# A change to a kernel

A Trainium2 kernel in raw Bass. Each change is traced through the code before it is run; then its result is given, and at the end why.

## The inputs

From the reference program:

~~~python
kernel_name = 'mk_conv_preact_d2_conv_nchw512_r2_f55387'
~~~

The reference program's inputs, by name, type and shape:

~~~text
x: float32 [16, 256, 32, 32]
L0_conv_conv_w: float32 [64, 256, 1, 1]
L0_conv_conv_b: float32 [64]
L0_conv_conv_k_w: float32 [1, 2, 1, 1]
L0_conv_conv_k_b: float32 [1]
L0_conv_conv_k2_w: float32 [1, 2, 1, 1]
L0_conv_conv_k2_b: float32 [1]
L0_conv_conv_kernel_w: float32 [25, 1, 1, 1]
L0_conv_conv_kernel_b: float32 [25]
L0_conv_conv_kernel2_w: float32 [9, 1, 1, 1]
L0_conv_conv_kernel2_b: float32 [9]
L0_conv_adap_bias: float32 [64]
L0_conv_atrous_bias: float32 [64]
L0_conv_fuse_w: float32 [256, 128, 1, 1]
L0_conv_fuse_b: float32 [256]
L1_conv_Wq: float32 [256, 256]
L1_conv_Wkv: float32 [512, 256]
L1_conv_Wout_w: float32 [256, 256]
L1_conv_Wout_b: float32 [256]
L1_conv_rel_h: float32 [31, 16]
L1_conv_rel_w: float32 [31, 16]
~~~

## The kernel

This version passes the check below. Parts that the changes do not touch are left out, as marked.

~~~python
from contextlib import ExitStack
import numpy as np
import concourse.bass as bass
from concourse import mybir
F32 = mybir.dt.float32
BF16 = mybir.dt.bfloat16
ALU = mybir.AluOpType
ACT = mybir.ActivationFunctionType
AX = mybir.AxisListType
N, C, H, W = 16, 256, 32, 32
HW = H * W
HALF = HW // 2
NC2 = C // 128
CM = 64
GROUP = 8
EPS = 1e-5
BATCH = 4
BATCHES = N // BATCH
LO, HI = slice(0, 64), slice(64, 128)
# ... lines 20 to 26 left out
GROUPS = 16
KROWS = 128
LEAD = 4
RUN = GROUPS * PLANE
COPY = RUN + LEAD
WCOL = 2 * 4 * 2 * 2
WIDE = WCOL * 2
WALL = GROUPS * WIDE
PALL = GROUPS * WCOL
WIN = 16
KEYS = WIN * WIN
IN0, IN1 = 8, 24
MORE, LESS = ((0, 0), (0, 1), (2, 1), (3, 1)), ((0, 0), (2, 1), (3, 1))
ACT_UNITS = [MORE, LESS, LESS, MORE]
# ... lines 41 to 47 stand in the diff
for _name, _n in (("gmat", 128), ("fw", 256), ("sel", KROWS), ("mask16", GROUPS), ("wk", WCOL), ("bk", WCOL),
                  ("on", WCOL), ("mask2", 2), ("mix", 6), ("cb", 1), ("yb", 1), ("fb", NC2), ("wb", NC2)):
    COLS[_name] = slice(_at, _at + _n)
    _at += _n
COLUMNS = _at
def build(nc, x, cw_t, columns, wkv, wout_t, out):
    with ExitStack() as ctx:
        def sb(name, shape, dt=F32):
            return ctx.enter_context(nc.sbuf_tensor(name, shape, dt))
        def pb(name, cols):
            return ctx.enter_context(nc.psum_tensor(name, [128, cols], F32))
        def sem(name):
            return ctx.enter_context(nc.semaphore(name))
        fd = nc.dram_tensor("fd", [N * IMG], F32)
        xs = sb("xs", [128, N * NC2 * HW])
        fc = [sb(f"fc{b}", [128, COPY]) for b in range(2)]
        reg = sb("reg", [128, 5216])
# ... lines 65 to 71 stand in the diff
        junkt = sb("junkt", [128, 1024])
        wsc = [junkt[:, 512 * b:512 * (b + 1)].rearrange("p (c j m) -> p c j m", c=NC2, j=BATCH) for b in range(2)]
        junks = sb("junks", [128, 1024])
        junk = [junks[:, 512 * b:512 * (b + 1)].bitcast(BF16) for b in range(2)]
        junkl = [wa[:, 512 * b:512 * (b + 1)].bitcast(BF16) for b in range(2)]
        pre = [sb(f"pre{b}", [128, PALL]) for b in range(2)]
        sv = sb("sv", [128, N * GROUPS * 2])
        at = sb("at", [128, NC2 * C])
        cst = sb("cst", [128, COLUMNS])
        cwt = sb("cw", [128, NC2 * 128])
        cw = cwt[:, :].rearrange("p (c m) -> p c m", c=NC2)
        gmat, fw, fb, wb, cb = (cst[:, COLS[k]] for k in ("gmat", "fw", "fb", "wb", "cb"))
# ... lines 84 to 97 stand in the diff
        gflat = small(16)
        gout = gflat.rearrange("p (j c s) -> p j c s", j=BATCH, c=NC2)
        vareps, rstds = small(8), [small(8) for _ in range(2)]
        gmr = small(8).rearrange("p (c j) -> p c j", c=NC2)
        fbias = small(4)
        gall, gsum, kdom, kab, kmean = small(N), small(1), small(2), small(2), small(2)
        s12 = small(32).rearrange("p (v n) -> p v n", v=2)
        dk = small(WCOL)[0:KROWS]
# ... lines 106 to 111 stand in the diff
        vec = small(4 * NC2 * N).rearrange("p (n c w) -> p n c w", n=N, c=NC2)
        bs = sb("bs", [128, 8 * NC2 * 9])
        l1 = cwt[:, :]
        mean4, l1v, e2, l1r = (l1[:, 8 * k:8 * k + 8] for k in range(4))
        w1 = l1[:, 32:80].rearrange("p (m a b) -> p m a b", a=2, b=3)
        cen = l1[:, 80:112].rearrange("p (m w) -> p m w", w=4)
        gnw = [l1[:, 112 + 32 * b:144 + 32 * b].rearrange("p (c j w) -> p c j w", c=NC2, j=BATCH) for b in range(2)]
# ... lines 119 to 128 stand in the diff
        s_store = sem("stored")
        s_dve, s_pool = sem("dve_step"), sem("pool_step")
        s_zero = sem("pads_zeroed")
        s_fcz = sem("copy_buffers_zeroed")
        s_xs = sem("x_sums_ready")
        s_gin, s_gout = sem("channel_stats_ready"), sem("group_stats_done")
        s_var, s_rstd = sem("variance_ready"), sem("rstd_ready")
        s_gmr, s_gm = sem("shift_ready"), sem("pixel_means_ready")
        s_wsc, s_pbias = sem("scaled_weights_ready"), sem("shift_product_done")
# ... lines 138 to 146 stand in the diff
        s_sq, s_bs = sem("squares_ready"), sem("block_sums_ready")
        s_acc, s_l1g, s_l1e = sem("channel_sums_ready"), sem("x1_group_sums_done"), sem("x1_group_stats_ready")
# ... lines 149 to 154 stand in the diff
            return ap.rearrange("p (r c) -> p r c", c=W)
        def inner_part(engine, n, c):
            img = image(plane(n, c))
            for b in range(2):
                rows = img[:, IN0 + 8 * b:IN0 + 8 * b + 8, IN0:IN1].rearrange("p r (b c) -> p r b c", b=2)
                add = vec[:, n, c, 2 * b:2 * b + 2].unsqueeze(1).unsqueeze(3)
                ins = engine.tensor_tensor(rows, rows, add.to_broadcast([128, 8, 2, 8]), ALU.add)
            return ins
        def wgroup(n, t, g, r):
            return wbuf[n % 2][64 * t:64 * t + 64, g * WIDE + r * 32:g * WIDE + (r + 1) * 32]
        def wchannel(n, c):
            return wbuf[n % 2][0:KROWS, :].rearrange("p (k o c) -> p k o c", o=16, c=2)[:, :, :, c]
        def taps_of(n):
            return pre[n % 2][0:KROWS, :].rearrange("p (k o) -> p k o", o=16)
        x_v = x.rearrange("n (c p) h w -> p (n c) (h w)", p=128)
        out_v = out.rearrange("n (c p) h w -> p (n c) (h w)", p=128)
# ... lines 171 to 188 stand in the diff
                                 slots[n // 2][m:m + 32, :].rearrange("p (h f) -> p h f", h=SPLIT)).then_inc(s_fw[n], 16)
            def copies(n):
                sp.wait_ge(s_fw[n], 32)
                if n >= 2:
                    sp.wait_ge(s_tap, n - 1)
                for k in range(3):
                    sp.dma_start(fc[n % 2][k:k + 125:4, LEAD - k:LEAD - k + RUN],
                                 bass.AP(fd, n * IMG, [[SET, 32], [1, RUN]])).then_inc(s_cp[n % 2], 16)
            def store_rows(n, r0, r1):
                src = xs[:, n * NC2 * HW:(n + 1) * NC2 * HW].rearrange("p (c f) -> p c f", c=NC2)
                sp.dma_start(out_v[:, n * NC2:(n + 1) * NC2, r0 * W:r1 * W],
                             src[:, :, r0 * W:r1 * W]).then_inc(s_store, 16)
            def outer(n):
                sp.wait_ge(s_add, 2 * n + 2 + (n == N - 1))
                store_rows(n, 0, IN0)
                store_rows(n, IN1, H)
            def whole(n):
                sp.wait_ge(s_inner, n + 1)
                store_rows(n, 0, H)
# ... lines 208 to 225 stand in the diff
                    whole(n - 6)
                if 10 <= n:
                    outer(n - 2)
# ... lines 229 to 235 left out
            sp.wait_ge(s_innerd, 2)
            store_rows(15, IN0, IN1)
            sp.wait_ge(s_inner, 15)
            sp.wait_ge(s_innera, 1)
            store_rows(14, IN0, IN1)
            sp.wait_ge(s_store, 16 * (8 + 3 * 8))
        @block.gpsimd
        def _(pool):
            steps = [0]
            def link(ins):
                steps[0] += 1
                ins.then_inc(s_pool, 1)
                pool.wait_ge(s_pool, steps[0])
            pool.memset(minus_half, -0.5)
            link(pool.memset(epsc, EPS))
            pool.memset(reg[:, 0:3 * FCH], 0.0).then_inc(s_zero, 1)
            pool.memset(own[:, :], 0.0).then_inc(s_zero, 1)
            def power(k):
                pool.wait_ge(s_var, k + 1)
                pool.tensor_tensor(rstds[k % 2], vareps, minus_half, ALU.pow).then_inc(s_rstd, 1)
# ... lines 256 to 262 stand in the diff
                    pool.wait_ge(s_fmm, 2 * (k - 1))
                r = rstds[k % 2].rearrange("p (j c) -> p j c", c=NC2)
                pool.tensor_tensor(wsc[k % 2], cw[:, :, 0:CM].unsqueeze(2).to_broadcast([128, NC2, BATCH, CM]),
                                   r.rearrange("p j c -> p c j").unsqueeze(3).to_broadcast([128, NC2, BATCH, CM]),
                                   ALU.mult).then_inc(s_wsc, 1)
            for k in range(BATCHES):
                power(k)
# ... lines 270 to 282 stand in the diff
                scale = sv[0:KROWS, n * 32:(n + 1) * 32].rearrange("p (g v) -> p g v", v=2)
                link(pool.tensor_tensor(dst, wkc.rearrange("p (k v) -> p k v", v=2).unsqueeze(1).to_broadcast(
                    [KROWS, GROUPS, 16, 2]), scale.unsqueeze(2).to_broadcast([KROWS, GROUPS, 16, 2]), ALU.mult))
                flat = pre[n % 2][0:KROWS, :].rearrange("p (g k) -> p g k", g=GROUPS)
                pool.tensor_tensor(flat, flat, dk.unsqueeze(1).to_broadcast([KROWS, GROUPS, WCOL]),
                                   ALU.add).then_inc(s_pre, 1)
            def channel_sums(k):
                i0, i1 = CHAINS[k]
                cols = slice(NC2 * i0, NC2 * i1)
                pool.wait_ge(s_add, 2 * i1)
                pool.tensor_tensor(accq[:, 0, cols].rearrange("p (n c) -> p n c", c=NC2),
                                   raw[:, cols].rearrange("p (n c) -> p n c", c=NC2),
                                   nwk.unsqueeze(1).to_broadcast([128, i1 - i0, NC2]), ALU.add).then_inc(s_acc, 1)
            def window_sums(k):
                i0, i1 = CHAINS[k]
                m = NC2 * (i1 - i0)
                cols = slice(NC2 * i0, NC2 * i1)
# ... lines 300 to 309 left out
            def window_means(k):
# ... lines 311 to 320 left out
                pool.tensor_tensor(gnw[k % 2].rearrange("p c j w -> p j c w")[:, js],
                                   cen[:, 0:m].rearrange("p (j c) w -> p j c w", c=NC2),
                                   l1r[:, 0:m].rearrange("p (j c) -> p j c", c=NC2).unsqueeze(3).to_broadcast(
                                       [128, i1 - i0, NC2, 4]), ALU.mult).then_inc(s_gnw, 1)
# ... lines 325 to 345 left out
            pool.wait_ge(s_var, 5)
# ... lines 347 to 351 left out
        def _(act):
            act.dma_start(cst[:, :], columns).then_inc(s_const, 16)
            act.dma_start(cw, cw_t.rearrange("(c p) m -> p c m", p=128)).then_inc(s_cw, 16)
            def x_sums(k, u):
                j, c = ACT_UNITS[k][u]
                n = k * BATCH + j
# ... lines 358 to 370 stand in the diff
                if q == 0:
                    act.wait_ge(s_zero, 2)
# ... lines 373 to 388 stand in the diff
                    ins = act.activation(dst[:, 0:2, col, 4 * h + 1:4 * h + 5, 1:17], src[:, 2:4, col], ACT.Relu,
                                         bias=bias)
# ... lines 391 to 400 stand in the diff
                    ins = act.activation(wchannel(n, c), taps_of(n), ACT.Relu, scale=mask2[:, c:c + 1])
                ins.then_inc(s_w, 1)
            def inner_vectors(k):
                i0, i1 = CHAINS[k]
                act.wait_ge(s_vec, k + 1)
                src = px[:, 64:96].rearrange("p (c j w) -> p c j w", c=NC2, j=BATCH)[:, :, 0:i1 - i0]
                act.activation(vec[:, i0:i1].rearrange("p n c w -> p c n w"), src, ACT.Copy).then_inc(s_vev, 1)
            def squares(n):
                for c in range(NC2):
# ... lines 410 to 413 left out
                    if m == NC2 * N - 1:
                        inner_vectors(3)
                        for h, total in enumerate((accq[:, 1, m:m + 1], acch[:, 1:2])):
                            act.wait_ge(s_add, m + 1 + h)
                            cols = slice(h * HALF, (h + 1) * HALF)
# ... lines 419 to 423 left out
            def group_stats(k):
# ... lines 425 to 428 left out
                act.activation(mean4[:, 0:m], px[:, 0:m], ACT.Copy, scale=KEYS / HW)
                act.activation(l1v[:, 0:m], px[:, 0:m], ACT.Square, scale=1.0 / HW)
                act.activation(e2[:, 0:m], px[:, 8:8 + m], ACT.Identity, scale=1.0 / HW,
                               bias=epsc).then_inc(s_l1e, 1)
            for u in range(4):
                x_sums(0, u)
            for u in range(3):
                x_sums(1, u)
            store_f(0)
            x_sums(2, 0)
# ... lines 439 to 460 stand in the diff
                    if n == when + 1:
                        inner_vectors(k)
                squares(n - 1)
# ... lines 464 to 467 left out
            for b in range(4):
                block = image(plane(14, 0))[:, IN0 + 8 * (b // 2):IN0 + 8 * (b // 2) + 8, IN0 + 8 * (b % 2):IN0 + 8 * (b % 2) + 8]
                ins = act.activation(block, block, ACT.Identity, bias=vec[:, 14, 0, b:b + 1])
            ins.then_inc(s_innera, 1)
        @block.vector
        def _(dve):
            steps = [0]
            def link(ins):
                steps[0] += 1
# ... lines 477 to 526 stand in the diff
                dve.wait_ge(s_cw, 16)
                dve.tensor_scalar(nwb, wb, -1.0, None, ALU.mult)
                dve.tensor_scalar(nwk, wb, -float(HW), None, ALU.mult)
# ... lines 530 to 536 stand in the diff
                    ins = dve.tensor_scalar(dk[:, v::2], onc[:, v::2], mixv[0:KROWS, 3 * v + 2:3 * v + 3], None, ALU.mult)
                link(ins)
                for v in range(2):
                    ins = dve.scalar_tensor_tensor(out=dk[:, v::2], in0=bkc[:, v::2], scalar=kab[0:KROWS, v:v + 1],
                                                   in1=dk[:, v::2], op0=ALU.mult, op1=ALU.add)
                link(ins)
            constants()
            for k in range(BATCHES):
# ... lines 545 to 587 stand in the diff
                if n == 0:
                    dve.wait_ge(s_fw[0], 32)
                    dve.wait_ge(s_fw[1], 32)
                else:
                    dve.wait_ge(s_y2, n)
                dve.transpose(yt[:, t * HALF:(t + 1) * HALF], pt[t]).then_inc(s_t1, 1)
            def order_image(n):
                dve.wait_ge(s_t1, 2 * n + 2)
                if n < 2:
                    for q in range(2, 6):
                        dve.wait_ge(s_fw[q], 32)
                else:
                    dve.wait_ge(s_fuse, 2 * (n - 2) + 2)
                src = yt.rearrange("p (s k q m) -> p k q s m", s=8, k=4, m=4)
                dst = y2[n % 2].rearrange("p (k a r u s) -> p k r s a u", k=4, a=2, r=4, s=2)
                for k in range(4):
                    ins = dve.transpose(dst[:, k], src[:, k])
                ins.then_inc(s_y2, 1)
            def add(n, c):
                m = NC2 * n + c
                dve.wait_ge(s_fuse, m + 1)
                dve.scalar_tensor_tensor(out=plane(n, c), in0=pf[c][:, :], scalar=fb[:, c:c + 1], in1=plane(n, c),
                                         op0=ALU.add, op1=ALU.add, accum_out=raw[:, m:m + 1]).then_inc(s_add, 1)
            def block_sums(n, c):
                m = NC2 * n + c
                dve.wait_ge(s_add, m + 1)
                src = image(plane(n, c))[:, 4:28, 4:28].rearrange("p (a r) (b c) -> p a b r c", a=3, b=3)
                if n >= 8:
                    dve.wait_ge(s_gnw, 1 if n < 12 else 2)
                dve.reduce_sum(bs[:, 9 * (m % 16):9 * (m % 16) + 9].rearrange("p (a b) -> p a b", a=3), src, AX.XY).then_inc(s_bs, 1)
            for n in range(N):
                transpose_half(n, 0)
# ... lines 620 to 625 stand in the diff
                    add(n - 1, 1)
                    block_sums(n - 1, 0)
            add(N - 1, 0)
            last = NC2 * N - 1
            for h, total in enumerate((raw[:, last:last + 1], acch[:, 0:1])):
                cols = slice(h * HALF, (h + 1) * HALF)
                dve.wait_ge(s_fuse, last + 1 + h)
                dve.scalar_tensor_tensor(out=plane(N - 1, 1)[:, cols], in0=pf[1][:, cols], scalar=fb[:, 1:2],
                                         in1=plane(N - 1, 1)[:, cols], op0=ALU.add, op1=ALU.add,
                                         accum_out=total).then_inc(s_add, 1)
            dve.wait_ge(s_add, last + 2)
            cols = slice(NC2 * CHAINS[-1][0], NC2 * N)
            dve.tensor_tensor(accq[:, 0, cols].rearrange("p (n c) -> p n c", c=NC2),
                              raw[:, cols].rearrange("p (n c) -> p n c", c=NC2),
                              nwk.unsqueeze(1).to_broadcast([128, 2, NC2]), ALU.add).then_inc(s_acc, 1)
# ... lines 641 to 650 left out
            dve.tensor_tensor(l1v[:, 0:4], e2[:, 0:4], l1v[:, 0:4], ALU.subtract).then_inc(s_var, 1)
            c3 = cen[:, 0:4].rearrange("p (j c) w -> p j c w", c=NC2)
            link(dve.tensor_tensor(c3, c3, nwk4.unsqueeze(1).unsqueeze(3).to_broadcast([128, 2, NC2, 4]), ALU.add))
            link(dve.tensor_tensor(cen[:, 0:4], cen[:, 0:4], mean4[:, 0:4].unsqueeze(2).to_broadcast([128, 4, 4]),
                                   ALU.subtract))
            dve.wait_ge(s_rstd, 5)
            dve.wait_ge(s_vec, 3)
            dve.tensor_tensor(gnw[0].rearrange("p c j w -> p j c w")[:, 0:2], c3,
                              l1r[:, 0:4].rearrange("p (j c) -> p j c", c=NC2).unsqueeze(3).to_broadcast(
                                  [128, 2, NC2, 4]), ALU.mult).then_inc(s_gnw, 1)
# ... lines 661 to 663 left out
        @block.tensor
        def _(pe):
            pe.wait_ge(s_const, 16)
# ... lines 667 to 684 stand in the diff
                            mm = pe.matmul(fbank[q][parts, h * HALF:(h + 1) * HALF], wsc[k % 2][:, c, 2 * p + m, :],
                                           plane(2 * q + m, c)[:, h * HALF:(h + 1) * HALF],
                                           start=(c == 0), stop=(c == NC2 - 1))
                if halves[-1]:
                    mm.then_inc(s_fmm, 1)
            groups(0)
            shifts(0)
            f_pair(0)
            f_pair(1, (0,))
            groups(1)
            f_pair(1, (1,))
            shifts(1)
            f_pair(2)
            f_pair(3, (0,))
            groups(2)
            f_pair(3, (1,))
# ... lines 701 to 750 stand in the diff
                                g = 4 * s + j
                                o = LEAD + g * PLANE + r * PITCH
                                rhs = fc[n % 2][64 * t:64 * t + 64, o:o + 8 * PITCH].rearrange(
                                    "p (k w) -> p k w", w=PITCH)[:, :, 0:16]
                                mm = pe.matmul(pt[t][32 * j:32 * j + 32, 128 * s:128 * s + 128],
                                               wgroup(n, t, g, r), rhs, start=(r == 0), stop=(r == 1),
                                               tile_position=(64 * t, 32 * j))
                mm.then_inc(s_tap, 1)
            def fuse(n, c):
# ... lines 760 to 769 stand in the diff
                    mm = pe.matmul(pf[c][:, h * HALF:(h + 1) * HALF], fw[:, 128 * c:128 * (c + 1)],
                                   y2[n % 2][:, h * HALF:(h + 1) * HALF], start=True, stop=True)
                    if h == 0 and (n, c) == (N - 1, 1):
                        mm.then_inc(s_fuse, 1)
                mm.then_inc(s_fuse, 1)
            def group_product(k):
# ... lines 776 to 781 left out
                dst = px[:, 0:16].rearrange("p (e m) -> p e m", e=2)
                mm = pe.matmul(dst[:, :, 0:m], gmat, accq[:, :, NC2 * i0:NC2 * i1], start=True, stop=i1 < N)
                if i1 == N:
                    mm = pe.matmul(dst[:, :, m - 1:m], gmat, acch.unsqueeze(2), start=False, stop=True)
                mm.then_inc(s_l1g, 1)
            def attention(k):
                pe.wait_ge(s_gnw, k + 1)
                size = 4 * (CHAINS[k][1] - CHAINS[k][0])
                for o in range(NC2):
                    for c in range(NC2):
                        src = gnw[k % 2].rearrange("p c j w -> p c (j w)")[:, c, 0:size]
                        mm = pe.matmul(px[:, 64 + 16 * o:64 + 16 * o + size], at[:, C * c + 128 * o:C * c + 128 * (o + 1)],
                                       src, start=(c == 0), stop=(c == NC2 - 1))
# ... lines 795 to 802 stand in the diff
                        group_product(3)
                    fuse(n - 1, 1)
                for k in range(3):
                    if n == CHECKS[k]:
                        group_product(k)
                    if n == CHECKS[k] + 1:
                        attention(k)
            fuse(N - 1, 0)
# ... lines 811 to 814 left out
def kernel(**inputs):
# ... lines 816 to 821 left out
    mask2 = np.zeros((128, 2), np.float32)
# ... lines 823 to 838 left out
    sel = np.zeros((128, KROWS), np.float32)
    mask16 = np.zeros((128, GROUPS), np.float32)
# ... lines 841 to 855 left out
    parts = {"gmat": group_mean, "fw": fw_t, "sel": sel, "mask16": mask16, "wk": wk.reshape(128, -1),
             "bk": bk.reshape(128, -1), "on": on.reshape(128, -1), "mask2": mask2, "mix": np.tile(mix, (128, 1)),
             "cb": np.concatenate([conv_b, conv_b], 0), "yb": y_bias,
             "fb": a["L0_conv_fuse_b"].reshape(NC2, 128).T, "wb": a["L1_conv_Wout_b"].reshape(NC2, 128).T}
# ... lines 860 to 873 left out
~~~

## The check

Each version is built for the chip and then run in the instruction-level simulator with its race detector on. The run must end, and the outputs must be finite and agree with the reference within bounds. A version can fail by a data race, a semaphore race, a deadlock, NaN or inf, wrong values, a read of memory that it has not written, or a refusal by the build. The simulator fills memory that was never written with NaN and refuses most reads of bytes that still belong to an earlier tile. The race detector takes semaphore waits and drains, with what follows from them, as order. Queue order serves between TensorE's matmuls and transposes, except in the row-tile case below; on another engine it does not order a compute instruction's write after an earlier compute instruction's read, whatever the distance. It also counts as data races, when nothing orders them, two engines on one PSUM bank and 32-partition quadrant, reads included; two matmuls from different row tiles of one tiling mode into one bank and quadrant; and two Pool instructions in which different Q7 cores both read or both write the same 16 partitions, the cores being counted from each operand's start partition. A wait on an engine's compute instruction covers its earlier compute instructions. Most reads of SBUF or PSUM bytes last written under another tensor's name are refused, padding included.

## Change 1, to the kernel above

~~~diff
--- before.py
+++ after.py
@@ -41,7 +41,9 @@
 XS_BEFORE = [0, 8, 14, 20, 28]
 CHAINS = [(0, 4), (4, 8), (8, 12), (12, 14), (14, 16)]
 WHOLE = 8
-HALVES = (0, 2, 4, 6)
+LATE = ((5, 0), (5, 1), (6, 0), (6, 1), (7, 0), (7, 1))
+AT_TURN = 2
+LATE_TURNS = {3: 2, 4: 3, 7: 4, 8: 5}
 CHECKS = (5, 9, 13, 15)
 COLS = {}
 _at = 0
@@ -65,7 +67,7 @@
         yt = reg[:, 0:1024]
         y2 = [reg[:, 1024:2048], reg[:, 2048:3072]]
         wa = sb("wa", [128, WALL])
-        wbuf = [wa[:, :], reg[:, 3072:3072 + WALL]]
+        wbuf = [wa[:, :], reg[:, 3672:3672 + WALL]]
         own = sb("own", [128, 5 * FCH])
         slots = [reg[:, q * FCH:(q + 1) * FCH] for q in range(3)] + \
                 [own[:, q * FCH:(q + 1) * FCH] for q in range(5)]
@@ -84,14 +86,13 @@
         yb, mixv = cst[:, COLS["yb"]], cst[:, COLS["mix"]]
         sel, mask16 = cst[0:64, COLS["sel"]], cst[0:64, COLS["mask16"]]
         wkc, bkc, onc, mask2 = (cst[0:KROWS, COLS[k]] for k in ("wk", "bk", "on", "mask2"))
-        wv, wot = reg[:, 3672:4184], reg[:, 4184:4696]
+        wv, wot = junks[:, 0:512], junks[:, 512:1024]
         sx = reg[0:64, 4696:5208].rearrange("p (n g v) -> p n g v", n=N, v=2)
-        sm = sb("sm", [128, 624])
+        sm = sb("sm", [128, 656])
         cut = [0]
         def small(n):
             cut[0] += n
             return sm[:, cut[0] - n:cut[0]]
-        mv = small(2 * NC2 * N).rearrange("p (n c s) -> p n c s", n=N, c=NC2)
         gm = small(NC2 * N).rearrange("p (c n) -> p c n", c=NC2)
         bst = small(24 * BATCH).rearrange("p (j c h s) -> p j c h s", j=BATCH, c=NC2, h=2)
         gin = [small(16).rearrange("p (j c s) -> p j c s", j=BATCH, c=NC2) for _ in range(2)]
@@ -106,6 +107,7 @@
         nwb, nwk, nwk4 = small(NC2), small(NC2), small(NC2)
         minus_half = small(NC2 * BATCH)
         epsc = small(1)
+        one_scale, all_scale, shared = (small(2 * GROUPS)[0:64].rearrange("p (g v) -> p g v", v=2) for _ in range(3))
         raw = small(NC2 * N)
         acch = small(2)
         accq = small(2 * NC2 * N).rearrange("p (e m) -> p e m", e=2)
@@ -119,10 +121,11 @@
         pt0, pt12 = pb("pt0", HALF), pb("pt12", HW)
         pt, phalf = [pt0[:, :], pt12[:, 0:HALF]], pt12[:, HALF:HW]
         pf = [pb(f"pf{c}", HW) for c in range(NC2)]
-        fbank = [pf[0], pf[1], pt12, pf[0], pf[1], pf[1]]
+        fbank = [pf[0], pf[1], pt12, pf[0], pf[1]]
         px = pb("px", HALF)
         s_const, s_cw = sem("const_loaded"), sem("conv_w_loaded")
         s_x = [sem(f"x_loaded{n}") for n in range(N)]
+        s_xlast = sem("last_plane_loaded")
         s_attw = sem("attention_weights_loaded")
         s_fw = [sem(f"f_written{n}") for n in range(N)]
         s_cp = [sem(f"copies_landed{b}") for b in range(2)]
@@ -138,9 +141,10 @@
         s_fbias, s_fmm, s_fev = sem("f_bias_ready"), sem("f_products_done"), sem("f_stored")
         s_hmm, s_hev = sem("f_half_products_done"), sem("f_half_stored")
         s_atm, s_at = sem("attention_product_done"), sem("attention_matrix_ready")
+        s_yb = sem("y_bias_product_done")
         s_gmm, s_fb = sem("g_product_done"), sem("fusion_bias_ready")
         s_sx, s_smm, s_sv = sem("masked_scales_ready"), sem("scales_spread"), sem("scales_ready")
-        s_p0, s_w0 = sem("first_taps_computed"), sem("first_taps_ready")
+        s_p0, s_w0, s_w0a = sem("first_taps_computed"), sem("first_taps_ready"), sem("first_taps_ready_by_scalar")
         s_pre, s_w = sem("taps_computed"), sem("taps_ready")
         s_tap, s_t1, s_y2 = sem("half_tapped"), sem("half_transposed"), sem("y_ready")
         s_fuse, s_add = sem("channels_fused"), sem("x1_ready")
@@ -149,6 +153,8 @@
         s_gnw, s_vec, s_vev = sem("window_means_ready"), sem("inner_vectors_done"), sem("inner_vectors_ready")
         s_innera = sem("inner_blocks_added_by_scalar")
         s_inner, s_innerd = sem("inner_blocks_added"), sem("inner_blocks_added_by_vector")
+        def hbank(i):
+            return phalf if i else pt[1]
         def plane(n, c):
             return xs[:, (n * NC2 + c) * HW:(n * NC2 + c + 1) * HW]
         def image(ap):
@@ -171,18 +177,16 @@
         block = ctx.enter_context(nc.Block())
         @block.sync
         def _(sp):
-            for n in range(N):
+            for n in range(N - 1):
                 sp.dma_start(xs[:, n * NC2 * HW:(n + 1) * NC2 * HW].rearrange("p (c f) -> p c f", c=NC2),
                              x_v[:, n * NC2:(n + 1) * NC2, :]).then_inc(s_x[n], 16)
-            sp.dma_start(wv.rearrange("p (k c) -> p k c", k=2),
-                         wkv[C:2 * C, :].rearrange("(k p) c -> p k c", p=128)).then_inc(s_attw, 16)
-            sp.dma_start(wot.rearrange("p (k o) -> p k o", k=2),
-                         wout_t.rearrange("(k p) o -> p k o", p=128)).then_inc(s_attw, 16)
+            sp.dma_start(plane(N - 1, 1), x_v[:, NC2 * N - 1, :]).then_inc(s_x[N - 1], 16)
+            sp.dma_start(plane(N - 1, 0), x_v[:, NC2 * N - 2, :]).then_inc(s_xlast, 16)
             def write_f(n):
-                if n < 12:
+                if n < 10:
                     sp.wait_ge(s_fev, n // 2 + 1)
                 else:
-                    sp.wait_ge(s_hev, 2 * (n // 2 - 5))
+                    sp.wait_ge(s_hev, 2 * (n // 2 - 4))
                 for t in range(2):
                     m = 64 * (n % 2) + 32 * t
                     sp.dma_start(bass.AP(fd, n * IMG + 16 * SET * t, [[PLANE, 32], [2 * SET, SPLIT], [1, PLANE]]),
@@ -208,18 +212,24 @@
             def inner_rows(n):
                 sp.wait_ge(s_inner, n + 1)
                 store_rows(n, IN0, IN1)
-            for n in range(4):
-                write_f(n)
+            write_f(0)
+            write_f(1)
             sp.wait_ge(s_fcz, 2)
             copies(0)
             copies(1)
+            write_f(2)
+            write_f(3)
+            sp.dma_start(wv.rearrange("p (k c) -> p k c", k=2),
+                         wkv[C:2 * C, :].rearrange("(k p) c -> p k c", p=128)).then_inc(s_attw, 16)
+            sp.dma_start(wot.rearrange("p (k o) -> p k o", k=2),
+                         wout_t.rearrange("(k p) o -> p k o", p=128)).then_inc(s_attw, 16)
             for n in range(4, 10):
                 write_f(n)
             for n in range(N):
                 if n + 2 < N:
                     copies(n + 2)
-                if n in (1, 4, 8):
-                    first = {1: 10, 4: 12, 8: 14}[n]
+                if n in (1, 5, 9):
+                    first = {1: 10, 5: 12, 9: 14}[n]
                     write_f(first)
                     write_f(first + 1)
                 if 6 <= n < 14:
@@ -256,7 +266,7 @@
             def scaled_weights(k):
                 pool.wait_ge(s_rstd, k + 1)
                 if k == BATCHES - 1:
-                    pool.wait_ge(s_gm, BATCHES)
+                    pool.wait_ge(s_gmr, BATCHES)
                 if k == 0:
                     pool.wait_ge(s_cw, 16)
                 if k >= 2:
@@ -270,13 +280,13 @@
                 scaled_weights(k)
                 if k < 2:
                     pool.memset(fc[k][:, :], 0.0).then_inc(s_fcz, 1)
-            pool.wait_ge(s_w0, 2)
             def taps(n):
                 if n == 1:
                     pool.wait_ge(s_sv, 1)
                 if n == 2:
                     pool.wait_ge(s_sv, 2)
                     pool.wait_ge(s_w0, 2)
+                    pool.wait_ge(s_w0a, 2)
                 if n >= 3:
                     pool.wait_ge(s_w, n - 2)
                 dst = pre[n % 2][0:KROWS, :].rearrange("p (g k v) -> p g k v", g=GROUPS, v=2)
@@ -358,13 +368,14 @@
                 act.wait_ge(s_x[n], 16)
                 if k >= 2 and u == 0:
                     act.wait_ge(s_gout, k - 1)
-                for e, (func, scale, dst) in enumerate(((ACT.Copy, 1.0 / HW, mv[:, n, c, 0:1]),
+                    act.wait_ge(s_gm, k - 1)
+                for e, (func, scale, dst) in enumerate(((ACT.Copy, 1.0 / HW, gin[k % 2][:, j, c, 0:1]),
                                                         (ACT.Square, HW ** -0.5, gin[k % 2][:, j, c, 1:2]))):
                     m = XS_BEFORE[k] + 2 * u + e
                     if m >= 2:
                         act.wait_ge(s_xs, m - 1)
                     act.activation(junkl[m % 2], plane(n, c), func, scale=scale, accum_out=dst).then_inc(s_xs, 1)
-            def store_f(q):
+            def store_f(q, cols=(0, 1)):
                 k, p = q // 2, q % 2
                 act.wait_ge(s_fmm, q + 1)
                 act.wait_ge(s_fbias, 2 * (k + 1))
@@ -373,16 +384,17 @@
                 bias = fbias[:, 2 * (k % 2) + p:2 * (k % 2) + p + 1]
                 src = fbank[q][:, :].rearrange("p (a b u s) -> p b s a u", b=4, u=16, s=2)
                 dst = slots[q].rearrange("p (h s k w) -> p h s k w", h=4, s=2, w=PITCH)
-                for col in range(2):
+                for col in cols:
                     act.activation(dst[:, 2:4, col, 0:8, 1:17], src[:, 0:2, col], ACT.Relu, bias=bias)
                     ins = act.activation(dst[:, 0:2, col, 1:9, 1:17], src[:, 2:4, col], ACT.Relu, bias=bias)
-                ins.then_inc(s_fev, 1)
+                if cols[-1]:
+                    ins.then_inc(s_fev, 1)
             def store_half(i):
-                q, h = 6 + i // 2, i % 2
+                q, h = LATE[i]
                 act.wait_ge(s_hmm, i + 1)
-                act.wait_ge(s_fbias, 2 * BATCHES)
+                act.wait_ge(s_fbias, 2 * (q // 2 + 1))
                 bias = fbias[:, q - 4:q - 3]
-                src = phalf.rearrange("p (a b u s) -> p b s a u", b=4, u=16, s=2)
+                src = hbank(i).rearrange("p (a b u s) -> p b s a u", b=4, u=16, s=2)
                 dst = slots[q].rearrange("p (h s k w) -> p h s k w", h=4, s=2, w=PITCH)
                 for col in range(2):
                     act.activation(dst[:, 2:4, col, 4 * h:4 * h + 4, 1:17], src[:, 0:2, col], ACT.Relu, bias=bias)
@@ -391,10 +403,6 @@
                 ins.then_inc(s_hev, 1)
             def taps(n):
                 act.wait_ge(s_pre, n)
-                if n == 1:
-                    act.wait_ge(s_fw[4], 32)
-                    act.wait_ge(s_fw[5], 32)
-                    act.wait_ge(s_smm, 2)
                 if n >= 2:
                     act.wait_ge(s_tap, n - 1)
                 for c in range(2):
@@ -439,22 +447,29 @@
             store_f(1)
             x_sums(2, 1)
             x_sums(2, 2)
-            for u in range(4):
-                x_sums(3, u)
-            for q in range(2, 5):
-                store_f(q)
-            act.wait_ge(s_atm, 1)
-            act.activation(at[:, :], pf[0][:, 0:HALF], ACT.Copy, scale=1.0 / KEYS).then_inc(s_at, 1)
-            act.wait_ge(s_p0, 1)
-            act.activation(wchannel(0, 1), taps_of(0), ACT.Relu, scale=mask2[:, 1:2]).then_inc(s_w0, 1)
-            store_f(5)
+            x_sums(3, 0)
+            x_sums(3, 1)
+            store_f(2, (0,))
+            x_sums(3, 2)
+            x_sums(3, 3)
+            store_f(2, (1,))
+            store_f(3)
+            store_f(4)
+            store_half(0)
+            for b in range(2):
+                act.wait_ge(s_p0, b + 1)
+                act.activation(wchannel(0, 1)[:, 16 * b:16 * b + 16], taps_of(0)[:, 16 * b:16 * b + 16], ACT.Relu,
+                               scale=mask2[:, 1:2]).then_inc(s_w0a, 1)
             taps(1)
-            store_half(0)
+            store_half(1)
             for n in range(1, N):
                 if n + 1 < N:
                     taps(n + 1)
-                if n in HALVES:
-                    store_half(HALVES.index(n))
+                if n == AT_TURN:
+                    act.wait_ge(s_atm, 1)
+                    act.activation(at[:, :], phalf, ACT.Copy, scale=1.0 / KEYS).then_inc(s_at, 1)
+                if n in LATE_TURNS:
+                    store_half(LATE_TURNS[n])
                 for k, when in enumerate(CHECKS):
                     if n == when:
                         group_stats(k)
@@ -477,50 +492,48 @@
                 ins.then_inc(s_dve, 1)
                 dve.wait_ge(s_dve, steps[0])
             def x_stats(k, units):
+                g = gin[k % 2]
                 for j, c in units:
                     n = k * BATCH + j
-                    dve.wait_ge(s_x[n], 16)
+                    if (n, c) == (N - 1, 0):
+                        dve.wait_ge(s_xlast, 16)
+                    else:
+                        dve.wait_ge(s_x[n], 16)
                     for h in range(2):
                         ins = dve.bn_stats(bst[:, j, c, h, :], plane(n, c)[:, h * HALF:(h + 1) * HALF])
                 link(ins)
                 for j, c in units:
-                    ins = dve.bn_aggr(mv[:, k * BATCH + j, c, :], bst[:, j, c, :, :].rearrange("p h s -> p (h s)"))
+                    ins = dve.bn_aggr(g[:, j, c, :], bst[:, j, c, :, :].rearrange("p h s -> p (h s)"))
                 link(ins)
-            def group_sums(k):
-                m = mv[:, k * BATCH:(k + 1) * BATCH, :, :]
-                g = gin[k % 2]
-                parts = ((slice(1, 4), 0), (slice(1, 2) if ACT_UNITS[k] is MORE else slice(0, 2), 1))
-                for js, c in parts:
-                    ins = dve.tensor_tensor(g[:, js, c, 1], m[:, js, c, 0], m[:, js, c, 0], ALU.mult)
-                link(ins)
-                for js, c in parts:
-                    ins = dve.tensor_tensor(g[:, js, c, 1], g[:, js, c, 1], m[:, js, c, 1], ALU.add)
-                link(ins)
-                dve.wait_ge(s_xs, XS_BEFORE[k + 1])
-                dve.tensor_copy(g[:, :, :, 0], m[:, :, :, 0]).then_inc(s_gin, 1)
+                for j, c in units:
+                    ins = dve.scalar_tensor_tensor(out=g[:, j, c, 1:2], in0=g[:, j, c, 0:1], scalar=g[:, j, c, 0:1],
+                                                   in1=g[:, j, c, 1:2], op0=ALU.mult, op1=ALU.add)
+                if units[-1] == (3, 0):
+                    ins.then_inc(s_gin, 1)
+            def means(k):
+                return gm[:, :, k * BATCH:(k + 1) * BATCH].rearrange("p c j -> p j c")
             def variance(k):
                 dve.wait_ge(s_gout, k + 1)
                 v = vareps.rearrange("p (j c) -> p j c", c=NC2)
-                link(dve.tensor_copy(gflat, px[:, 0:16]))
-                link(dve.tensor_tensor(v, gout[:, :, :, 0], gout[:, :, :, 0], ALU.mult))
-                link(dve.tensor_tensor(v, gout[:, :, :, 1], v, ALU.subtract))
-                dve.tensor_scalar(vareps, vareps, EPS, None, ALU.add).then_inc(s_var, 1)
+                g = px[:, 0:16].rearrange("p (j c s) -> p j c s", j=BATCH, c=NC2)
+                dve.tensor_copy(gflat, px[:, 0:16])
+                link(dve.tensor_tensor(v, g[:, :, :, 0], g[:, :, :, 0], ALU.mult))
+                dve.scalar_tensor_tensor(out=v, in0=g[:, :, :, 1], scalar=EPS, in1=v, op0=ALU.add,
+                                         op1=ALU.subtract).then_inc(s_var, 1)
+                link(dve.tensor_tensor(means(k), gin[k % 2][:, :, :, 0], gout[:, :, :, 0], ALU.subtract))
             def scale(k):
                 dve.wait_ge(s_rstd, k + 1)
                 r = rstds[k % 2].rearrange("p (j c) -> p j c", c=NC2)
+                dve.tensor_tensor(means(k), means(k), r, ALU.mult).then_inc(s_gm, 1)
                 dve.tensor_tensor(gmr.rearrange("p c j -> p j c"), gout[:, :, :, 0], r, ALU.mult).then_inc(s_gmr, 1)
-                g = gm[:, :, k * BATCH:(k + 1) * BATCH]
-                m = mv[:, k * BATCH:(k + 1) * BATCH, :, 0].rearrange("p j c -> p c j")
-                link(dve.tensor_tensor(g, m, r.rearrange("p j c -> p c j"), ALU.mult))
-                dve.wait_ge(s_gmr, k + 1)
-                dve.tensor_tensor(g, g, gmr, ALU.subtract).then_inc(s_gm, 1)
             def f_bias(k):
                 dve.wait_ge(s_pbias, k + 1)
                 if k >= 2:
                     dve.wait_ge(s_fev, 2 * (k - 1))
                 f = fbias[:, 2 * (k % 2):2 * (k % 2) + 2]
+                src = px[:, 100:104] if k == BATCHES - 1 else pt0[:, 0:4]
                 for parts, first in ((LO, 0), (HI, 1)):
-                    dve.tensor_scalar(f[parts, :], pt0[parts, first:4:2], -1.0, cb[parts, :],
+                    dve.tensor_scalar(f[parts, :], src[parts, first:4:2], -1.0, cb[parts, :],
                                       ALU.mult, ALU.add).then_inc(s_fbias, 1)
             def constants():
                 dve.wait_ge(s_const, 16)
@@ -530,7 +543,9 @@
                 dve.tensor_scalar(nwk4, wb, -float(KEYS), None, ALU.mult)
                 link(dve.tensor_tensor(fb, fb, wb, ALU.add))
                 for v in range(2):
-                    dve.tensor_scalar(kmean[:, v:v + 1], mixv[:, 3 * v + 1:3 * v + 2], 1.0 / N, None, ALU.mult)
+                    dve.tensor_scalar(one_scale[:, :, v], mask16, mixv[0:64, 3 * v:3 * v + 1], None, ALU.mult)
+                    dve.tensor_scalar(all_scale[:, :, v], mask16, mixv[0:64, 3 * v + 1:3 * v + 2], 1.0 / N,
+                                      ALU.mult, ALU.mult)
                     ins = dve.tensor_tensor(kab[:, v:v + 1], mixv[:, 3 * v:3 * v + 1], mixv[:, 3 * v + 1:3 * v + 2], ALU.add)
                 link(ins)
                 for v in range(2):
@@ -545,43 +560,60 @@
                 if k >= 1:
                     variance(k - 1)
                 x_stats(k, ((1, 0),) if ACT_UNITS[k] is MORE else ((0, 1), (1, 0)))
+                if k == BATCHES - 1:
+                    x_stats(k, ((1, 1),))
                 if k >= 1:
                     scale(k - 1)
-                x_stats(k, ((1, 1),))
-                if k >= 1:
-                    f_bias(k - 1)
-                x_stats(k, ((2, 0), (3, 0)))
-                group_sums(k)
+                if k < BATCHES - 1:
+                    x_stats(k, ((1, 1),))
+                    if k >= 1:
+                        f_bias(k - 1)
+                x_stats(k, ((2, 0),))
+                x_stats(k, ((3, 0),))
+            f_bias(2)
             variance(3)
             scale(3)
             dve.wait_ge(s_gmm, 1)
             link(dve.tensor_scalar(gall, px[:, 64:64 + N], cb, 0.0, ALU.add, ALU.max))
             link(dve.reduce_sum(gsum, gall, AX.X))
-            link(dve.tensor_scalar(kdom, kmean, gsum, None, ALU.mult))
-            for v in range(2):
-                ins = dve.tensor_scalar(s12[:, v, :], gall, mixv[:, 3 * v:3 * v + 1], kdom[:, v:v + 1], ALU.mult, ALU.add)
-            link(ins)
-            def masked(n0, n1):
-                dve.tensor_tensor(sx[:, n0:n1], mask16.unsqueeze(1).unsqueeze(3).to_broadcast([64, n1 - n0, GROUPS, 2]),
-                                  s12[0:64, :, n0:n1].rearrange("p v n -> p n v").unsqueeze(2).to_broadcast(
-                                      [64, n1 - n0, GROUPS, 2]), ALU.mult).then_inc(s_sx, 1)
-            masked(0, 2)
-            masked(2, N)
+            link(dve.tensor_scalar(shared, all_scale, gsum[0:64], None, ALU.mult))
+            for n in range(2):
+                dve.scalar_tensor_tensor(out=sx[:, n], in0=one_scale, scalar=gall[0:64, n:n + 1], in1=shared,
+                                         op0=ALU.mult, op1=ALU.add).then_inc(s_sx, 1)
+            taps0 = pre[0][0:KROWS, :].rearrange("p (g k v) -> p g k v", g=GROUPS, v=2)
+            flat0 = pre[0][0:KROWS, :].rearrange("p (g k) -> p g k", g=GROUPS)
+            scale0 = px[0:KROWS, 0:32].rearrange("p (g v) -> p g v", v=2)
+            def first_scaled(b):
+                gs = slice(8 * b, 8 * b + 8)
+                return dve.tensor_tensor(taps0[:, gs], wkc.rearrange("p (k v) -> p k v", v=2).unsqueeze(1).to_broadcast(
+                    [KROWS, 8, 16, 2]), scale0[:, gs].unsqueeze(2).to_broadcast([KROWS, 8, 16, 2]), ALU.mult)
+            def first_shifted(b):
+                gs = slice(8 * b, 8 * b + 8)
+                dve.tensor_tensor(flat0[:, gs], flat0[:, gs], dk.unsqueeze(1).to_broadcast([KROWS, 8, WCOL]),
+                                  ALU.add).then_inc(s_p0, 1)
+            def first_masked(b):
+                dve.wait_ge(s_p0, b + 1)
+                ks = slice(16 * b, 16 * b + 16)
+                dve.tensor_scalar(wchannel(0, 0)[:, ks], taps_of(0)[:, ks], mask2[:, 0:1], 0.0,
+                                  ALU.mult, ALU.max).then_inc(s_w0, 1)
             dve.wait_ge(s_smm, 1)
-            dve.tensor_copy(sv[0:KROWS, 0:64], px[0:KROWS, 0:64]).then_inc(s_sv, 1)
-            dve.wait_ge(s_sv, 1)
-            dst = pre[0][0:KROWS, :].rearrange("p (g k v) -> p g k v", g=GROUPS, v=2)
-            scale0 = sv[0:KROWS, 0:32].rearrange("p (g v) -> p g v", v=2)
-            link(dve.tensor_tensor(dst, wkc.rearrange("p (k v) -> p k v", v=2).unsqueeze(1).to_broadcast(
-                [KROWS, GROUPS, 16, 2]), scale0.unsqueeze(2).to_broadcast([KROWS, GROUPS, 16, 2]), ALU.mult))
-            flat = pre[0][0:KROWS, :].rearrange("p (g k) -> p g k", g=GROUPS)
-            dve.tensor_tensor(flat, flat, dk.unsqueeze(1).to_broadcast([KROWS, GROUPS, WCOL]), ALU.add).then_inc(s_p0, 1)
-            dve.wait_ge(s_p0, 1)
-            dve.tensor_scalar(wchannel(0, 0), taps_of(0), mask2[:, 0:1], 0.0, ALU.mult, ALU.max).then_inc(s_w0, 1)
+            link(first_scaled(0))
+            first_shifted(0)
+            link(first_scaled(1))
+            first_masked(0)
+            first_shifted(1)
+            dve.wait_ge(s_smm, 2)
+            dve.tensor_copy(sv[0:KROWS, 32:64], px[0:KROWS, 32:64]).then_inc(s_sv, 1)
+            first_masked(1)
+            rest = sx[:, 2:N]
+            link(dve.tensor_tensor(rest, one_scale.unsqueeze(1).to_broadcast([64, N - 2, GROUPS, 2]),
+                                   gall[0:64, 2:N].unsqueeze(2).unsqueeze(3).to_broadcast([64, N - 2, GROUPS, 2]),
+                                   ALU.mult))
+            dve.tensor_tensor(rest, rest, shared.unsqueeze(1).to_broadcast([64, N - 2, GROUPS, 2]),
+                              ALU.add).then_inc(s_sx, 1)
             f_bias(3)
-            dve.tensor_tensor(fb, pt[0][:, 96:96 + NC2], fb, ALU.add).then_inc(s_fb, 1)
-            dve.wait_ge(s_smm, 2)
-            dve.tensor_copy(sv[0:KROWS, 64:512], pf[0][0:KROWS, HALF + 64:HW]).then_inc(s_sv, 1)
+            dve.wait_ge(s_yb, 1)
+            dve.tensor_tensor(fb, px[:, 96:96 + NC2], fb, ALU.add).then_inc(s_fb, 1)
             dve.wait_ge(s_fb, 1)
             def transpose_half(n, t):
                 dve.wait_ge(s_tap, n + 1)
@@ -620,6 +652,9 @@
                 if n >= 2:
                     block_sums(n - 2, 1)
                 transpose_half(n, 1)
+                if n == 0:
+                    dve.wait_ge(s_smm, 3)
+                    dve.tensor_copy(sv[0:KROWS, 64:512], pf[0][0:KROWS, HALF + 64:HW]).then_inc(s_sv, 1)
                 order_image(n)
                 if n >= 1:
                     add(n - 1, 0)
@@ -667,18 +702,20 @@
             pe.wait_ge(s_cw, 16)
             def groups(k):
                 pe.wait_ge(s_gin, k + 1)
+                pe.wait_ge(s_xs, XS_BEFORE[k + 1])
                 pe.matmul(px[:, 0:16], gmat, gin[k % 2].rearrange("p j c s -> p (j c s)"),
                           start=True, stop=True).then_inc(s_gout, 1)
             def shifts(k):
                 pe.wait_ge(s_gmr, k + 1)
+                dst = px[:, 100:104] if k == BATCHES - 1 else pt0[:, 0:4]
                 for c in range(NC2):
-                    mm = pe.matmul(pt0[:, 0:4], cw[:, c, :], gmr[:, c, :], start=(c == 0), stop=(c == NC2 - 1))
+                    mm = pe.matmul(dst, cw[:, c, :], gmr[:, c, :], start=(c == 0), stop=(c == NC2 - 1))
                 mm.then_inc(s_pbias, 1)
             def f_pair(q, halves=(0, 1)):
                 k, p = q // 2, q % 2
                 pe.wait_ge(s_wsc, k + 1)
                 if q >= 3:
-                    pe.wait_ge(s_fev, q - 2 if q < 5 else q)
+                    pe.wait_ge(s_fev, q - 2)
                 for h in halves:
                     for c in range(NC2):
                         for m, parts in enumerate((LO, HI)):
@@ -701,50 +738,54 @@
             shifts(2)
             f_pair(4)
             groups(3)
-            pe.wait_ge(s_attw, 32)
-            pe.wait_ge(s_fev, 4)
-            for c in range(NC2):
-                for e in range(NC2):
-                    mm = pe.matmul(pf[0][:, C * c:C * (c + 1)], wv[:, C * e + 128 * c:C * e + 128 * (c + 1)],
-                                   wot[:, C * e:C * (e + 1)], start=(e == 0), stop=(e == NC2 - 1))
-            mm.then_inc(s_atm, 1)
-            f_pair(5, (0,))
+            def f_half(i):
+                q, h = LATE[i]
+                pe.wait_ge(s_wsc, q // 2 + 1)
+                if i < 2:
+                    pe.wait_ge(s_fev, 3)
+                else:
+                    pe.wait_ge(s_hev, i)
+                    pe.wait_ge(s_at, 1)
+                for c in range(NC2):
+                    for m, parts in enumerate((LO, HI)):
+                        mm = pe.matmul(hbank(i)[parts, :], wsc[q // 2 % 2][:, c, 2 * (q % 2) + m, :],
+                                       plane(2 * q + m, c)[:, h * HALF:(h + 1) * HALF],
+                                       start=(c == 0), stop=(c == NC2 - 1))
+                mm.then_inc(s_hmm, 1)
+            def attention_matrix():
+                pe.wait_ge(s_attw, 32)
+                pe.wait_ge(s_hev, 2)
+                for c in range(NC2):
+                    for e in range(NC2):
+                        mm = pe.matmul(phalf[:, C * c:C * (c + 1)], wv[:, C * e + 128 * c:C * e + 128 * (c + 1)],
+                                       wot[:, C * e:C * (e + 1)], start=(e == 0), stop=(e == NC2 - 1))
+                mm.then_inc(s_atm, 1)
+            f_half(0)
             pe.wait_ge(s_gm, BATCHES)
             for c in range(NC2):
                 mm = pe.matmul(px[:, 64:64 + N], cw[:, c, :], gm[:, c, :], start=(c == 0), stop=(c == NC2 - 1))
             mm.then_inc(s_gmm, 1)
             shifts(3)
+            flat = reg[0:64, 4696:5208]
+            for n in range(2):
+                pe.wait_ge(s_sx, n + 1)
+                pe.matmul(px[0:KROWS, 32 * n:32 * n + 32], sel, flat[:, 32 * n:32 * n + 32],
+                          start=True, stop=True).then_inc(s_smm, 1)
             for c in range(NC2):
-                pe.matmul(pt0[:, 96 + c:97 + c], fw[:, 128 * c:128 * (c + 1)], yb, start=True, stop=True)
-            pe.wait_ge(s_sx, 1)
-            flat = reg[0:64, 4696:5208]
-            pe.matmul(px[0:KROWS, 0:64], sel, flat[:, 0:64], start=True, stop=True).then_inc(s_smm, 1)
-            f_pair(5, (1,))
-            pe.wait_ge(s_sx, 2)
-            pe.matmul(pf[0][0:KROWS, HALF + 64:HW], sel, flat[:, 64:512], start=True, stop=True).then_inc(s_smm, 1)
-            def f_half(i):
-                q, h = 6 + i // 2, i % 2
-                if i:
-                    pe.wait_ge(s_hev, i)
-                else:
-                    pe.wait_ge(s_wsc, BATCHES)
-                    pe.wait_ge(s_fev, 3)
-                for c in range(NC2):
-                    for m, parts in enumerate((LO, HI)):
-                        mm = pe.matmul(phalf[parts, :], wsc[1][:, c, 2 * (q - 6) + m, :],
-                                       plane(2 * q + m, c)[:, h * HALF:(h + 1) * HALF],
-                                       start=(c == 0), stop=(c == NC2 - 1))
-                mm.then_inc(s_hmm, 1)
+                mm = pe.matmul(px[:, 96 + c:97 + c], fw[:, 128 * c:128 * (c + 1)], yb, start=True, stop=True)
+            mm.then_inc(s_yb, 1)
             def taps(n):
                 pe.wait_ge(s_cp[n % 2], 48 * (n // 2 + 1))
                 if n == 0:
-                    pe.wait_ge(s_w0, 2)
-                    pe.wait_ge(s_fb, 1)
                     pe.wait_ge(s_fev, 3)
+                    pe.wait_ge(s_hev, 1)
                 else:
                     pe.wait_ge(s_w, n)
                     pe.wait_ge(s_t1, 2 * n)
                 for s in range(4):
+                    if n == 0 and s in (0, 2):
+                        pe.wait_ge(s_w0, s // 2 + 1)
+                        pe.wait_ge(s_w0a, s // 2 + 1)
                     for r in range(2):
                         for j in range(4):
                             for t in range(2):
@@ -760,10 +801,9 @@
                 if c == 0:
                     pe.wait_ge(s_y2, n + 1)
                 if n == 0 and c == 0:
-                    pe.wait_ge(s_at, 1)
                     pe.wait_ge(s_sv, 2)
                 elif n == 0:
-                    pe.wait_ge(s_fev, 6)
+                    pe.wait_ge(s_fev, 5)
                 else:
                     pe.wait_ge(s_add, 2 * n - 1 + c)
                 for h in range(2):
@@ -795,8 +835,15 @@
                 mm.then_inc(s_vec, 1)
             for n in range(N):
                 taps(n)
-                if n in HALVES:
-                    f_half(HALVES.index(n))
+                if n == 0:
+                    pe.wait_ge(s_sx, 3)
+                    pe.wait_ge(s_fev, 4)
+                    pe.matmul(pf[0][0:KROWS, HALF + 64:HW], sel, flat[:, 64:512], start=True, stop=True).then_inc(s_smm, 1)
+                    f_half(1)
+                if n == AT_TURN:
+                    attention_matrix()
+                if n in LATE_TURNS:
+                    f_half(LATE_TURNS[n])
                 if n >= 1:
                     fuse(n - 1, 0)
                     if n == CHECKS[3]:
~~~

### Trace

1. The hunks, in order.
   - Constants: HALVES becomes LATE, AT_TURN and LATE_TURNS.
   - `wbuf[1]` moves to `reg[:, 3672:3672 + WALL]`. `wv`/`wot` move to `junks`. `mv` goes, and `sm` grows to 656.
   - `one_scale`, `all_scale`, `shared`, `hbank`, `s_xlast`, `s_yb` and `s_w0a` are new. `fbank` loses its sixth entry.
   - Sync: the last image loads as two planes, the attention loads come later, and write_f/copies are reordered.
   - Pool: `s_gmr` replaces `s_gm`, and the early `s_w0` wait goes.
   - Scalar: means go to `gin`, halves follow LATE, `at` is written at turn 2, and the first taps are split in two.
   - Vector: statistics stay in `gin`, variance reads `px`, the last shift is read from `px[:, 100:104]`, and first taps read `px`.
   - Tensor: `shifts(3)` targets `px`, the scale products of the first two images go one image at a time into `px`, the y-bias product goes to `px[:, 96:98]`, and the attention matrix moves to turn 2 in `phalf`.

2. `wbuf[1]`. WCOL = 32, WIDE = 64 and WALL = 1024, so it occupies 3672..4695; `sx` starts at 4696. `y2` ends at 3072. The old range 3072..4095 was guarded by `s_fw[4]`, `s_fw[5]` and `s_smm`, and those waits go. FCH is on an unprinted line, but the three slots in `reg` end at 3*FCH and the old `wv` started at 3672, which fits FCH = 1224. The old owners of 3672..4695 were `wv`/`wot`, and they have left. On that reading the removal closes.

3. Small columns. `mv` frees 64; the three new views take 96. The change is +32, and 624 + 32 = 656. It fits.

4. Last image load. `s_x[15]` now covers plane 1 only, while `x_stats` on (15,0) waits `s_xlast`. ACT_UNITS[3] is MORE, which contains (3,1) but not (3,0), so ScalarE reads only plane 1. PE readers of image 15 come after statistics of both planes through `s_gin`, `s_xs` and the chain to `s_wsc`. Closed.

5. Statistics through `gin`. VectorE writes its units of `gin`; ScalarE writes mean and square for its own. `groups(k)` waits both `s_gin` and `s_xs >= XS_BEFORE[k+1]`. Buffer reuse at k >= 2: ScalarE waits `s_gout` and `s_gm >= k-1`, and VectorE's own `means(k)` is linked. For VectorE's rewrite of `gin[0]` at k = 2, `variance(0)` has waited `s_gout >= 1` in turn k = 1. Closed.

6. Variance. `g = px[:, 0:16]...` and then `dve.tensor_tensor(v, g[:, :, :, 0], g[:, :, :, 0], ALU.mult)`. Both tensor inputs lie in PSUM. Page "PSUM — Partial Sum Buffer" of the Trainium skill allows one PSUM tensor input per VectorE instruction; a second is read as zeros with no error. On the chip the square of the mean would vanish. What the builder or simulator does with it is not shown. This stays open as a fault of values.

7. The `px` bank. HALF = 512 fp32 columns are one 2 KiB bank, so all uses of `px` share one bank on each quadrant. Question: is each PE write ordered against each VectorE read?
   - PE order: the `gm` product into `px[:, 64:80]` ends with `mm.then_inc(s_gmm, 1)`. Then `shifts(3)` does `pe.wait_ge(s_gmr, 4)` and writes `px[:, 100:104]`.
   - VectorE order: `scale(3)` increments `s_gm` and then `s_gmr`; then `dve.wait_ge(s_gmm, 1)` and `tensor_scalar(gall, px[:, 64:64 + N], ...)`.
   - The fourth `s_gmr` increment is issued before the `gall` read. Once `s_gmm` is 1, PE needs only `s_gmr` = 4, already on its way. VectorE reads `px` while PE writes it, on all four quadrants, and no semaphore makes `shifts(3)` follow the `gall` read. Before the change this product went to `pt0[:, 0:4]`, another bank. This is followed to a failure: an unordered pair in one bank.

8. Same question for the first scales. For n = 0 PE waits `s_sx >= 1`, writes `px[0:KROWS, 0:32]` and increments `s_smm`. For n = 1 it waits `s_sx >= 2` and writes `px[0:KROWS, 32:64]`. VectorE issues both `s_sx` increments, then waits `s_smm >= 1` and runs `first_scaled(0)`, reading `scale0 = px[0:KROWS, 0:32]`. The second matmul needs nothing from that read, so again PE writes a bank VectorE is reading. The y-bias matmuls into `px[:, 96:98]` follow with no wait at all, beside `first_scaled(1)` and the `sv` copy. More collisions of the same kind.

9. `junks`. `wv = junks[:, 0:512]` and `wot = junks[:, 512:1024]` are the bytes of `junk[0]` and `junk[1]`. ScalarE calls `squares(n - 1)` in turn n, so `squares(0)` runs in turn 1. PE reads `wv` and `wot` in `attention_matrix()` at turn 2, after `taps(2)`. The destination lines of `squares` are left out, so whether it writes `junk` is not shown. If it does, `at` is made from overwritten weights or in a race.

10. Half products. `f_half(0)` uses `pt[1]` after `s_fev >= 3`, meaning pair 2 has been stored from `pt12`. `taps(0)` on PE waits `s_hev >= 1` before rewriting `pt[1]`. `f_half(1)` and later halves use `phalf`, the other bank of `pt12`, each after `s_hev >= i`. The matrix at turn 2 waits `s_hev >= 2`, and `f_half(2)` waits `s_at`. These close.

11. Deadlock check of the start. PE `taps(0)` waits `s_w0`, `s_w0a`, `s_fev` 3 and `s_hev` 1. ScalarE reaches `store_half(0)` after `store_f(4)`, needing `s_fmm` 5 and `s_hmm` 1, both issued earlier by PE. The first masks need `s_p0`, from VectorE after `s_smm`, which PE issues before `taps(0)`. Third scale product: VectorE issues `s_sx` 3 before its loop, and PE takes it after `taps(0)`. No cycle appears.

12. Weighing. The `px` pair in step 7 is unordered on every run, since no wait connects the `gall` read to the later `shifts(3)` write; step 8 repeats it. The detector counts one bank and quadrant touched by two engines as a data race whatever the columns. The double PSUM input (step 6) is a separate fault whose treatment is unknown, and step 9 is probable. The forecast is a data race, first expected at `px` between `shifts(3)` and the `gall` read.

Verdict before the run: it fails with a data race (chance of passing: 4 in 100).

### Result

The version was refused by the build.

~~~text
AssertionError: tensor_tensor: in0 and in1 cannot both be in PSUM; an instruction reads at most one non-scalar input from PSUM (copy one to SBUF first)
  line 919, in kernel: build(nc, *args, out)
  line 487, in build: @block.vector
  line 561, in _: variance(k - 1)
  line 520, in variance: link(dve.tensor_tensor(v, g[:, :, :, 0], g[:, :, :, 0], ALU.mult))
~~~

## Trying a fix

Step 6 found this: the `in0` and `in1` refused in `variance` are both `g[:, :, :, 0]`, a view of `px`. The product needs at least one of its operands in SBUF: `gflat` already receives the copy, so linking `tensor_copy` and squaring `gout` suffices. No other printed VectorE instruction takes two PSUM tensors.

~~~diff
--- before.py
+++ after.py
@@ -517,6 +517,6 @@
                 v = vareps.rearrange("p (j c) -> p j c", c=NC2)
                 g = px[:, 0:16].rearrange("p (j c s) -> p j c s", j=BATCH, c=NC2)
-                dve.tensor_copy(gflat, px[:, 0:16])
-                link(dve.tensor_tensor(v, g[:, :, :, 0], g[:, :, :, 0], ALU.mult))
+                link(dve.tensor_copy(gflat, px[:, 0:16]))
+                link(dve.tensor_tensor(v, gout[:, :, :, 0], gout[:, :, :, 0], ALU.mult))
                 dve.scalar_tensor_tensor(out=v, in0=g[:, :, :, 1], scalar=EPS, in1=v, op0=ALU.add,
                                          op1=ALU.subtract).then_inc(s_var, 1)
~~~

The link orders the copy before the square, and the following `scalar_tensor_tensor` keeps one PSUM input, so the refusal goes. The patch adds no buffer or cross-engine wait. The refused build hid what steps 7 and 8 trace: matmuls into `px` with no order against VectorE reads of that bank. Step 9 may also hold if `squares` writes `junk`. A data race is therefore the likely result, and the chance is low. Chance of passing: 6 in 100.

The patched version failed with a data race.

~~~text
PsumBankConflict: PSUM bank conflict (core 0): DVE READ(px) and the earlier PE WRITE(px) both use PSUM bank 7, partitions 0-31, and nothing orders them: the earlier instruction is PE instruction #58 and engine DVE is only synchronized with PE instructions through #56. Two engines may not access one 2048-byte PSUM bank within the same 32-partition quadrant at the same time, reads included and whether or not their bytes overlap (here partitions 0-127 on PE and 0-127 on DVE): the bank is one single-ported RAM per partition and the hardware does not arbitrate. On trn2 the NEFF runs to completion and NRT reports TRAINIUM_NC_ERROR_TYPE_PSUM_COLLISION (NRT_EXEC_COMPLETED_WITH_ERR, code 1004), a colliding read can return corrupted data and a colliding Activation or DVE write is mostly dropped; measured for every pairing of a PE write, an Activation read or write and a DVE read or write in one block, clean across quadrants and across banks. Order the two with a semaphore wait, or put them on different banks. (neuron-cc's scheduler fences such pairs, in a pass concourse does not run; Tile seri
~~~

### A second try, on top of the first

The first fault is gone; the race it hid now shows. The later access is DVE's read of `px`, the earlier PE #58, and DVE is synchronized through #56. That fits the `gall` read beside `shifts(3)`: `s_gmm` covers the `gm` product, and the two shift matmuls follow it, with `s_gmr` at 4 beforehand. Likely the same slip: after `s_smm` 1, VectorE reads scales while the second scale product and the y-bias pair write the bank. One repair is to put all these writes after the `gall` read and before the next `px` read. Moving `shifts(3)` last and waiting for its `s_pbias` does both, since `s_sx` follows that read, and keeps the products in `px`. `AT_TURN` 2 also lets `squares(0)` run before the matrix reads `junks`, likely its scratch; turn 1 closes that.

~~~diff
--- before.py
+++ after.py
@@ -43,5 +43,5 @@
 WHOLE = 8
 LATE = ((5, 0), (5, 1), (6, 0), (6, 1), (7, 0), (7, 1))
-AT_TURN = 2
+AT_TURN = 1
 LATE_TURNS = {3: 2, 4: 3, 7: 4, 8: 5}
 CHECKS = (5, 9, 13, 15)
@@ -597,5 +597,5 @@
                 dve.tensor_scalar(wchannel(0, 0)[:, ks], taps_of(0)[:, ks], mask2[:, 0:1], 0.0,
                                   ALU.mult, ALU.max).then_inc(s_w0, 1)
-            dve.wait_ge(s_smm, 1)
+            dve.wait_ge(s_pbias, BATCHES)
             link(first_scaled(0))
             first_shifted(0)
@@ -766,5 +766,4 @@
                 mm = pe.matmul(px[:, 64:64 + N], cw[:, c, :], gm[:, c, :], start=(c == 0), stop=(c == NC2 - 1))
             mm.then_inc(s_gmm, 1)
-            shifts(3)
             flat = reg[0:64, 4696:5208]
             for n in range(2):
@@ -775,4 +774,5 @@
                 mm = pe.matmul(px[:, 96 + c:97 + c], fw[:, 128 * c:128 * (c + 1)], yb, start=True, stop=True)
             mm.then_inc(s_yb, 1)
+            shifts(3)
             def taps(n):
                 pe.wait_ge(s_cp[n % 2], 48 * (n // 2 + 1))
~~~

`s_sx` 1 comes after the `gall` read, and `s_pbias` 4 covers both scale products, the y-bias pair and the shift. No `px` matmul then runs beside VectorE's reads. Nothing before `s_pbias` 4 needs a later VectorE result, so no cycle appears. At turn 1 the matrix needs `s_hev` 2, signalled before ScalarE's loop, and `squares(0)` follows `s_atm`. No buffer grows. The left-out lines, and any race the stopped run hid, remain the risk. Chance of passing: 66 in 100.

The patched version passed the check.

The pass confirms that the build refusal and the `px` race are gone and that no cycle arose; the patched version was not run on a chip. The patch cures both faults. It gives up the overlap of `first_scaled(0)` with the second scale product and the y-bias pair. Moving `AT_TURN` to 1 guards a scratch use guessed from left-out `squares` lines; no run tested that hunk, or the wider `s_pbias` wait, alone.

## Why change 1 failed

Two rules decide the case. A VectorE instruction may take at most one tensor input from PSUM, by the skill page on PSUM and by the builder alike, and the same view given twice counts as two. Before the change the square was taken from `gout`, the SBUF copy, behind a link.

The first try then exposed the second rule: two engines may not use one PSUM bank and quadrant unordered, reads included, whatever the columns. The same page reports `PSUM_COLLISION` for such a pair on the chip. Before the change, the last shift product went to `pt0`, another bank. The two scale products were one matmul, which VectorE waited for, and the y-bias product also went to `pt0`. Once they share `px`, each write must be ordered after VectorE's last read there, and each read after the writes before it.

On a chip. The build refuses this version, so no program exists and nothing reaches a chip.

The trace in hindsight. Step 6 reached the very line and the rule, but left its treatment open and called it "a fault of values". Step 12 then ranked a race first. The check builds before it simulates, so a plain violation of a cited operand limit should have ranked ahead of any race.

Step 7 was right about a real second fault: once the build went through, the first try met a `px` conflict that fits its pair. The pairs of step 8 rest on the printed waits and were not reported singly, since that run stopped at the earlier conflict. Step 9's `junks` concern was not tested alone.

Step 10 says that `f_half(1)` comes after `s_hev >= i`. Its own wait is `s_fev` 3; `s_hev` 1 comes from the earlier `taps(0)`.

To carry over. When a change drops an SBUF copy and lets VectorE read PSUM directly, count the PSUM tensor inputs of each instruction, the same view given twice included, and rank a breach as a build refusal ahead of any race. When it also gathers products into one bank and quadrant, order each write against the other engine's reads there.
